# A change to a kernel

A Trainium2 kernel in Tile for eight cores. Each change is traced through the code before it is run; then its result is given, and at the end why.

## The inputs

From the reference program:

~~~python
kernel_name = 'mk_hybrid_d1_jaxref_r8_0824bc'
~~~

The reference program's inputs, by name, type and shape, before any split over the cores:

~~~text
L0_attn_a_x: bfloat16 [1, 1024, 512]
L0_attn_a_wq: bfloat16 [512, 512]
L0_attn_a_wk: bfloat16 [512, 512]
L0_attn_a_wv: bfloat16 [512, 512]
L0_attn_a_wo: bfloat16 [512, 512]
L0_attn_b_Wq: bfloat16 [4096, 512]
L0_attn_b_Wk: bfloat16 [1024, 512]
L0_attn_b_Wv: bfloat16 [1024, 512]
L0_attn_b_Wo: bfloat16 [512, 4096]
L0_attn_b_q_norm_w: bfloat16 [128]
L0_attn_b_k_norm_w: bfloat16 [128]
L0_ffn_W_base: bfloat16 [512, 512]
L0_ffn_b_base: bfloat16 [512]
L0_ffn_W_router: bfloat16 [8, 512]
L0_ffn_lora_A: bfloat16 [8, 16, 512]
L0_ffn_lora_B: bfloat16 [8, 512, 16]
~~~

## The kernel

This version passes the check below. Lines that stand in the diff are not repeated here, as marked.

~~~python
# ... lines 1 to 4 stand in the diff
BF = mybir.dt.bfloat16
F32 = mybir.dt.float32
AF = mybir.ActivationFunctionType
AX = mybir.AxisListType
OP = mybir.AluOpType
G8 = [list(range(8))]
ALL = ("core_a", "core_b", "hbm")
# ... lines 12 to 18 stand in the diff
        "L0_attn_b_Wq": (ALL, None),
        "L0_attn_b_Wk": (ALL, None),
        "L0_attn_b_Wv": (ALL, None),
        "L0_attn_b_Wo": (None, ALL),
    }
def _tables():
    t = np.arange(1024, dtype=np.float64).reshape(8, 128).T
    trig = np.concatenate([np.cos(t), np.sin(t)], axis=1).astype(np.float32)
    u = np.arange(1024)[None, :] - 896 - np.arange(128)[:, None]
    rel = np.where(u <= 0, -u.astype(np.float32), np.float32(-NEG)).astype(np.float32)
    start = 2 ** (-(2 ** (-(math.log2(32) - 3))))
    sl = np.array([start * start**i for i in range(32)], dtype=np.float32)
# ... lines 31 to 37 stand in the diff
    out = outs[0]
    trig_np, rel_np, slopes_np, packed_np = _tables()
    trig_d = nc.inline_tensor(trig_np, name="trig")
    rel_d = nc.inline_tensor(rel_np, name="rel")
    slopes_d = nc.inline_tensor(slopes_np, name="slopes")
# ... lines 43 to 48 stand in the diff
        def big():
# ... lines 50 to 100 stand in the diff
        mhalf = cst.tile([128, 8], F32, name="mhalf")
# ... lines 102 to 320 stand in the diff
        VB = cst.tile([128, 8, 128], BF, name="VB")
        Ob = cst.tile([128, 8, 512], BF, name="Ob")
# ... lines 323 to 329 stand in the diff
            for c in range(4):
                nc.tensor.matmul(pq[:, 512:768], lhsT=xj[:, c, :], rhs=wkvT[:, c, :], start=c == 0, stop=c == 3)
            sq = wrk.tile([128, 5, 128], F32, name="sq", tag="sq")
            nc.scalar.activation(sq[:].rearrange("p a b -> p (a b)"), pq[:, 0:640], AF.Square)
            ss = wrk.tile([128, 5], F32, name="ss", tag="ss")
            nc.vector.reduce_sum(ss[:], sq[:], axis=AX.X)
            nc.vector.tensor_scalar(ss[:], ss[:], 1.0 / 128.0, 1e-6, OP.mult, OP.add)
            ri = wrk.tile([128, 5], F32, name="ri", tag="ri")
            nc.gpsimd.tensor_tensor(ri[:], ss[:], mhalf[:, 0:5], OP.pow)
            qk = wrk.tile([128, 5, 128], BF, name="qkn", tag="qkn")
            nc.vector.tensor_mul(qk[:], pq[:, 0:640].rearrange("p (a b) -> p a b", a=5), ri[:].unsqueeze(2).to_broadcast([128, 5, 128]))
            nc.scalar.copy(VB[:, j, :], pq[:, 640:768])
            pt = mid([128, 5, 128], BF)
            for i in range(5):
                nc.tensor.transpose(pt[:, i, :], qk[:, i, :], ident)
            nc.scalar.copy(QB[:, j], pt[:, 0:4, :])
# ... lines 346 to 352 stand in the diff
                for k0 in range(0, n, 512):
                    k1 = min(k0 + 512, n)
                    nc.tensor.matmul(S[:, k0:k1], lhsT=QB[:, j, h, :], rhs=KB[:, k0:k1], start=True, stop=True)
                sb = wrk.tile([128, 1024], F32, name="sb", tag="sb")
                nm = wrk.tile([128, 1], F32, name="nmb", tag="nmb", bufs=4)
# ... lines 358 to 367 stand in the diff
            rec = wrk.tile([128, 4], F32, name="recb", tag="recb")
            nc.vector.reciprocal(rec[:], sums[:])
            on = wrk.tile([128, 4, 128], BF, name="on", tag="on")
# ... lines 371 to 377 stand in the diff
        for j in range(8):
            project_b(j)
# ... lines 380 to 392 stand in the diff
            cc.wait_inc(cc.sems[0], n, acquire=[RF[:]])
        ov = out[0].rearrange("(j r p) f -> j p r f", j=8, r=8)
        for j in range(8):
            nc.sync.dma_start(out=ov[j], in_=RF[16 * j:16 * j + 16])
~~~

## The check

Each version is built for the chip and then run in the instruction-level simulator with its race detector on. The run must end, and the outputs must be finite and agree with the reference within bounds. A version can fail by a data race, a semaphore race, a deadlock, NaN or inf, wrong values, a read of memory that it has not written, or a refusal by the build. The simulator fills memory that was never written with NaN and refuses most reads of bytes that still belong to an earlier tile. Tile gives a tile its slot at its first write; tiles of one tag take their slots in the order in which the code first writes them, while other ready work may be reordered; a deadlock over slots is found when the kernel is built.

## Change 1, to the kernel above

~~~diff
--- before.py
+++ after.py
@@ -1,4 +1,5 @@
 import math
+import ml_dtypes
 import numpy as np
 import concourse.bass as bass
 from concourse import mybir
@@ -12,7 +13,6 @@
 NEG = -1e30
 def input_shard_spec():
     return {
-        "L0_attn_a_x": (None, ALL, None),
         "L0_attn_a_wq": (ALL, None),
         "L0_attn_a_wk": (ALL, None),
         "L0_attn_a_wv": (ALL, None),
@@ -31,7 +31,7 @@
     slopes = np.broadcast_to(sl.reshape(8, 1, 4), (8, 128, 4)).copy()
     i = np.arange(128)
     mask_q = np.where(i[None, :] <= i[:, None], 0.0, NEG).astype(np.float32)
-    packed = np.concatenate([np.eye(128, dtype=np.float32), mask_q, mask_q.T], axis=1)
+    packed = np.concatenate([np.eye(128, dtype=np.float32), mask_q, mask_q.T], axis=1).astype(ml_dtypes.bfloat16)
     return trig, rel, slopes, packed
 def kernel(tc, ins, outs):
     nc = tc.nc
@@ -43,6 +43,7 @@
     packed_d = nc.inline_tensor(packed_np, name="packed")
     from contextlib import ExitStack
     with ExitStack() as es:
+        es.enter_context(tc.manual_schedule())
         cst = es.enter_context(tc.sbuf_pool(name="cst", bufs=1))
         wrk = es.enter_context(tc.sbuf_pool(name="wrk", bufs=2))
         ps = es.enter_context(tc.psum_pool(name="ps", bufs=1))
@@ -50,51 +51,58 @@
             return ps.tile([128, 1024], F32, name="big", tag="big", bufs=2)
         def mid(shape, dt):
             return ps.tile(shape, dt, name="mid", tag="mid", bufs=2)
-        def otile(shape):
-            return ps.tile(shape, F32, name="otile", tag="otile", bufs=1)
         def misc(shape, dt):
-            return ps.tile(shape, dt, name="misc", tag="misc", bufs=1)
-        xn = cst.tile([128, 512], BF, name="xn")
-        nc.sync.dma_start(out=xn[:], in_=ins["L0_attn_a_x"][0])
-        packf = cst.tile([128, 384], F32, name="packf")
-        nc.scalar.dma_start(out=packf[:], in_=packed_d[:, :])
+            return ps.tile(shape, dt, name="misc", tag="misc", bufs=2)
+        x_in = ins["L0_attn_a_x"][0]
+        xn = cst.tile([128, 8, 512], BF, name="xn")
+        packb = cst.tile([128, 384], BF, name="packb")
         wqk = cst.tile([128, 512], BF, name="wqk")
         wv = cst.tile([64, 512], BF, name="wv")
+        trig = cst.tile([128, 2, 8], F32, name="trig_s")
+        nc.sync.dma_start(out=xn[:, 0, :], in_=x_in[0:128])
+        nc.scalar.dma_start(out=packb[:], in_=packed_d[:, :])
         nc.sync.dma_start(out=wqk[0:64], in_=ins["L0_attn_a_wq"][:, :])
-        nc.sync.dma_start(out=wqk[64:128], in_=ins["L0_attn_a_wk"][:, :])
+        nc.scalar.dma_start(out=wqk[64:128], in_=ins["L0_attn_a_wk"][:, :])
         nc.sync.dma_start(out=wv[:], in_=ins["L0_attn_a_wv"][:, :])
-        trig = cst.tile([128, 2, 8], F32, name="trig_s")
-        nc.sync.dma_start(out=trig[:].rearrange("p a b -> p (a b)"), in_=trig_d[:, :])
-        def load4(name, src, eng):
-            t = cst.tile([128, 4, 512], BF, name=name)
-            eng.dma_start(out=t[:], in_=src[:, :].rearrange("(a p) c -> p a c", p=128))
+        nc.scalar.dma_start(out=trig[:].rearrange("p a b -> p (a b)"), in_=trig_d[:, :])
+        nc.sync.dma_start(out=xn[:, 1, :], in_=x_in[128:256])
+        xT = cst.tile([128, 4, 1024], BF, name="xT")
+        for c in range(4):
+            nc.sync.dma_start_transpose(out=xT[:, c, 256:1024], in_=x_in[256:1024, 128 * c:128 * c + 128])
+        nc.sync.dma_start(out=xn[:, 2:4, :], in_=x_in[256:512].rearrange("(j p) c -> p j c", p=128))
+        nc.sync.dma_start(out=xn[:, 4:8, :], in_=x_in[512:1024].rearrange("(j p) c -> p j c", p=128))
+        def weight_T(name, src, rows=512):
+            t = cst.tile([128, 4, rows], BF, name=name)
+            for c in range(4):
+                nc.sync.dma_start_transpose(out=t[:, c, :], in_=src[:, 128 * c:128 * c + 128])
             return t
-        wo_n = load4("wo_n", ins["L0_attn_a_wo"], nc.sync)
-        wb_n = load4("wb_n", ins["L0_ffn_W_base"], nc.sync)
+        woT = weight_T("woT", ins["L0_attn_a_wo"])
+        wbT = weight_T("wbT", ins["L0_ffn_W_base"])
+        wqT = weight_T("wqT", ins["L0_attn_b_Wq"])
+        wobT = weight_T("wobT", ins["L0_attn_b_Wo"])
         la_n = cst.tile([128, 512], BF, name="la_n")
         nc.sync.dma_start(out=la_n[:], in_=ins["L0_ffn_lora_A"][:, :, :].rearrange("e r d -> (e r) d"))
         wr_n = cst.tile([8, 512], BF, name="wr_n")
         nc.sync.dma_start(out=wr_n[:], in_=ins["L0_ffn_W_router"][:, :])
-        lb_n = cst.tile([128, 4, 8, 16], BF, name="lb_n")
-        for e in range(8):
-            nc.sync.dma_start(out=lb_n[:, :, e, :], in_=ins["L0_ffn_lora_B"][e].rearrange("(a p) r -> p a r", p=128))
-        bb = cst.tile([1, 512], BF, name="bb")
-        nc.sync.dma_start(out=bb[:], in_=ins["L0_ffn_b_base"][:].unsqueeze(0))
-        wq_n = load4("wq_n", ins["L0_attn_b_Wq"], nc.sync)
+        lb_n = cst.tile([128, 8, 4, 16], BF, name="lb_n")
+        nc.sync.dma_start(out=lb_n[:].rearrange("p e a r -> p (e a) r"), in_=ins["L0_ffn_lora_B"][:, :, :].rearrange("e (a p) r -> p (e a) r", p=128))
         wkv_n = cst.tile([128, 2, 512], BF, name="wkv_n")
         nc.sync.dma_start(out=wkv_n[:, 0, :], in_=ins["L0_attn_b_Wk"][:, :])
         nc.sync.dma_start(out=wkv_n[:, 1, :], in_=ins["L0_attn_b_Wv"][:, :])
-        wob_n = load4("wob_n", ins["L0_attn_b_Wo"], nc.sync)
+        bb = cst.tile([1, 512], BF, name="bb")
+        nc.sync.dma_start(out=bb[:], in_=ins["L0_ffn_b_base"][:].unsqueeze(0))
         nw = cst.tile([128, 2], BF, name="nw")
         nc.sync.dma_start(out=nw[:, 0:1], in_=ins["L0_attn_b_q_norm_w"][:].unsqueeze(1))
         nc.sync.dma_start(out=nw[:, 1:2], in_=ins["L0_attn_b_k_norm_w"][:].unsqueeze(1))
         rel = cst.tile([128, 1024], F32, name="rel_s")
         nc.sync.dma_start(out=rel[:], in_=rel_d[:, :])
         pid = nc.sync.partition_id()
+        XR = cst.tile([128, 512], BF, name="XR")
+        x_rows = x_in.rearrange("(j r p) f -> r j p f", j=8, r=8)[bass.ds(pid, 1)]
+        for j in range(8):
+            nc.sync.dma_start(out=XR[16 * j:16 * j + 16], in_=x_rows[0, j])
         slope = cst.tile([128, 4], F32, name="slope")
         nc.sync.dma_start(out=slope[:], in_=slopes_d[bass.ds(pid, 1), :, :].rearrange("o p f -> (o p) f"))
-        packb = cst.tile([128, 384], BF, name="packb")
-        nc.vector.tensor_copy(packb[:], packf[:])
         ident = packb[:, 0:128]
         mask_q = packb[:, 128:256]
         mask_k = packb[:, 256:384]
@@ -102,219 +110,298 @@
         nc.vector.memset(mhalf[:], -0.5)
         ones = cst.tile([128, 128], BF, name="ones")
         nc.vector.memset(ones[:], 1.0)
+        wsc = cst.tile([128, 1], F32, name="wsc")
+        nc.vector.memset(wsc[0:64], 0.25)
+        nc.vector.memset(wsc[64:128], 1.0)
         stage = []
         for j in range(8):
-            s = cst.tile([128, 2, 4, 32], BF, name=f"stage{j}")
-            nc.gpsimd.memset(s[:], 0.0)
-            nc.gpsimd.memset(s[:, 1, :, 16:17], 1.0)
-            stage.append(s)
+            sg = cst.tile([128, 2, 4, 32], BF, name=f"stage{j}")
+            stage.append(sg)
         vaug = cst.tile([128, 8, 4, 17], BF, name="vaug")
+        def stage_init(j):
+            nc.gpsimd.memset(stage[j][:], 0.0)
+            nc.gpsimd.memset(stage[j][:, 1, :, 16:17], 1.0)
+        stage_init(0)
+        stage_init(1)
         nc.gpsimd.memset(vaug[:], 1.0)
         def evict(dst, src, eng):
             if eng == "a":
                 nc.scalar.copy(dst, src)
             else:
                 nc.vector.tensor_copy(dst, src)
-        def transpose4(dst, src_of, eng, rows=128):
-            pt = misc([128, 4, 128], BF)
-            for i in range(4):
+        def transpose4(dst, src_of, eng, rows=128, n=4):
+            pt = misc([128, n, 128], BF)
+            for i in range(n):
                 nc.tensor.transpose(pt[:, i, 0:rows], src_of(i), ident[0:rows, 0:rows])
             evict(dst, pt[:, :, 0:rows], eng)
-        def rstd_of(dst, var, eps):
-            ve = wrk.tile([128, 1], F32, name="ve", tag="ve")
-            nc.vector.tensor_scalar(ve[:], var, eps, None, OP.add)
-            nc.gpsimd.tensor_tensor(dst, ve[:], mhalf[:, 0:1], OP.pow)
-        def mean_var(src):
-            st = wrk.tile([128, 6], F32, name="bnst", tag="bnst")
-            mv = wrk.tile([128, 2], F32, name="bnmv", tag="bnmv")
-            nc.vector.bn_stats(st[:], src)
-            nc.vector.bn_aggr(mv[:], st[:])
-            return mv
-        pay = cst.tile([128, 516], BF, name="pay")
-        XA = cst.tile([128, 8, 516], BF, name="XA")
-        XR = cst.tile([128, 512], BF, name="XR")
-        R1 = cst.tile([128, 8, 64], BF, name="R1")
-        transpose4(pay[:, 0:512].rearrange("p (a b) -> p a b", a=4), lambda i: xn[:, 128 * i:128 * i + 128], "v")
-        mv = mean_var(xn[:])
-        sp = cst.tile([128, 2], F32, name="sp")
-        nc.vector.tensor_scalar(sp[:, 0:1], mv[:, 0:1], -1.0, None, OP.mult)
-        rstd_of(sp[:, 1:2], mv[:, 1:2], 1e-5)
-        nc.vector.tensor_copy(pay[:, 512:514], sp[:])
-        nc.vector.tensor_sub(pay[:, 514:516], sp[:], pay[:, 512:514])
-        with tc.collective(replica_groups=G8, shared_outs=[XA[:], XR[:]], sems=2) as cc:
-            n = cc.remote_dma_broadcast_einops(XA[:], pay[:], remote_sem=cc.sems[0], repeat="R p f -> S p R f")
-            cc.wait_inc(cc.sems[0], n, acquire=[XA[:]])
-            n = cc.remote_dma_broadcast_einops(XR[:], xn[:], remote_sem=cc.sems[1], rearrange="R (S p) f -> S (R p) f")
-            cc.wait_inc(cc.sems[1], n, acquire=[XR[:]])
-        nc.gpsimd.tensor_scalar(wqk[0:64], wqk[0:64], 0.25, None, OP.mult)
+        def merge(*lists):
+            items = []
+            for n, (steps, lo, hi) in enumerate(lists):
+                for i, f in enumerate(steps):
+                    items.append((lo + (hi - lo) * (i + 0.5) / len(steps), n, i, f))
+            items.sort(key=lambda e: e[:3])
+            for e in items:
+                e[3]()
+        wsum = cst.tile([128, 2], F32, name="wsum")
+        wscr = cst.tile([64, 512], BF, name="wscr")
+        nc.vector.reduce_sum(wsum[:, 0:1], wqk[:], axis=AX.X)
+        nc.scalar.activation(wscr[:], wv[:], AF.Copy, accum_out=wsum[0:64, 1:2])
+        wng = cst.tile([128, 2], F32, name="wng")
+        wqk_c = cst.tile([128, 512], BF, name="wqk_c")
+        wv_c = cst.tile([64, 512], BF, name="wv_c")
+        nc.vector.tensor_scalar(wng[:, 0:1], wsum[:, 0:1], -1.0 / 512, None, OP.mult)
+        nc.vector.tensor_scalar(wqk_c[:], wqk[:], wng[:, 0:1], wsc[:], OP.add, OP.mult)
+        nc.vector.tensor_scalar(wng[0:64, 1:2], wsum[0:64, 1:2], -1.0 / 512, None, OP.mult)
+        nc.vector.tensor_scalar(wv_c[:], wv[:], wng[0:64, 1:2], None, OP.add)
         wqkvT = cst.tile([128, 4, 192], BF, name="wqkvT")
-        transpose4(wqkvT[:, :, 0:128], lambda i: wqk[:, 128 * i:128 * i + 128], "v")
-        transpose4(wqkvT[:, :, 128:192], lambda i: wv[:, 128 * i:128 * i + 128], "a", rows=64)
-        rs_ps = misc([128, 192], F32)
-        for c in range(4):
-            nc.tensor.matmul(rs_ps[:], lhsT=ones[:], rhs=wqkvT[:, c, :], start=c == 0, stop=c == 3)
-        rowsum = cst.tile([128, 192], F32, name="rowsum")
-        nc.vector.tensor_copy(rowsum[:], rs_ps[:])
-        st8 = cst.tile([128, 8, 2], F32, name="st8")
-        nc.vector.tensor_add(st8[:], XA[:, :, 512:514], XA[:, :, 514:516])
-        cs8 = cst.tile([128, 2, 8], F32, name="cs8")
-        for i in range(2):
-            nc.vector.tensor_mul(cs8[:, i, :], trig[:, i, :], st8[:, :, 1])
-        KT = cst.tile([128, 1024], BF, name="KT")
-        QT = cst.tile([128, 8, 128], BF, name="QT")
+        rst = cst.tile([128, 8], F32, name="rst")
+        QKT = cst.tile([128, 2, 1024], BF, name="QKT")
         QT2 = cst.tile([128, 8, 128], BF, name="QT2")
         Oa = cst.tile([128, 8, 64], BF, name="Oa")
+        R1 = cst.tile([128, 8, 64], BF, name="R1")
         def project_a(j):
-            pq = misc([128, 192], F32)
-            for c in range(4):
-                nc.tensor.matmul(pq[:], lhsT=XA[:, j, 128 * c:128 * c + 128], rhs=wqkvT[:, c, :], start=c == 0, stop=c == 3)
-            tmp = wrk.tile([128, 192], F32, name="tmp", tag="tmp")
-            nc.vector.scalar_tensor_tensor(tmp[:], rowsum[:], st8[:, j, 0:1], pq[:], OP.mult, OP.add)
-            A = wrk.tile([128, 8, 8, 2], F32, name="ropeA", tag="ropeA")
-            B = wrk.tile([128, 8, 8, 2], F32, name="ropeB", tag="ropeB")
-            nc.scalar.activation(A[:].rearrange("p a b c -> p (a b c)"), tmp[:, 0:128], AF.Copy, scale=cs8[:, 0, j:j + 1])
-            nc.scalar.activation(B[:].rearrange("p a b c -> p (a b c)"), tmp[:, 0:128], AF.Copy, scale=cs8[:, 1, j:j + 1])
-            nc.scalar.activation(vaug[:, j, :, 0:16], tmp[:, 128:192].rearrange("p (h d) -> p h d", h=4), AF.Copy, scale=st8[:, j, 1:2])
-            sg = stage[j][:].rearrange("p a h d -> p (a h) d")
-            nc.gpsimd.tensor_tensor(sg[:, :, 0:8], A[:, :, :, 0], B[:, :, :, 1], OP.subtract)
-            nc.gpsimd.tensor_tensor(sg[:, :, 8:16], A[:, :, :, 1], B[:, :, :, 0], OP.add)
-            pt = misc([128, 2, 128], BF)
-            for i in range(2):
-                nc.tensor.transpose(pt[:, i, :], stage[j][:, i].rearrange("p h d -> p (h d)"), ident)
-            nc.scalar.copy(QT[:, j, :], pt[:, 0, :])
-            nc.scalar.copy(KT[:, 128 * j:128 * j + 128], pt[:, 1, :])
+            steps = []
+            box = {}
+            def stats():
+                st = wrk.tile([128, 6], F32, name="bnst", tag="bnst")
+                mv = wrk.tile([128, 2], F32, name="bnmv", tag="bnmv")
+                nc.vector.bn_stats(st[:], xn[:, j, :])
+                nc.vector.bn_aggr(mv[:], st[:])
+                ve = wrk.tile([128, 1], F32, name="ve", tag="ve")
+                nc.vector.tensor_scalar(ve[:], mv[:, 1:2], 1e-5, None, OP.add)
+                nc.gpsimd.tensor_tensor(rst[:, j:j + 1], ve[:], mhalf[:, 0:1], OP.pow)
+            def xpose():
+                transpose4(xT[:, :, 128 * j:128 * j + 128], lambda i: xn[:, j, 128 * i:128 * i + 128], "a")
+            def proj():
+                pq = misc([128, 192], F32)
+                for c in range(4):
+                    nc.tensor.matmul(pq[:], lhsT=xT[:, c, 128 * j:128 * j + 128], rhs=wqkvT[:, c, :], start=c == 0, stop=c == 3)
+                tmp = wrk.tile([128, 8, 8, 2], F32, name="tmp", tag="tmp")
+                nc.scalar.activation(tmp[:].rearrange("p a b c -> p (a b c)"), pq[:, 0:128], AF.Copy, scale=rst[:, j:j + 1])
+                nc.scalar.activation(vaug[:, j, :, 0:16], pq[:, 128:192].rearrange("p (h d) -> p h d", h=4), AF.Copy, scale=rst[:, j:j + 1])
+                box["tmp"] = tmp
+            def rope():
+                tmp = box["tmp"]
+                A = wrk.tile([128, 8, 8, 2], F32, name="ropeA", tag="ropeA")
+                B = wrk.tile([128, 8, 8, 2], F32, name="ropeB", tag="ropeB")
+                nc.gpsimd.tensor_scalar(A[:], tmp[:], trig[:, 0, j:j + 1], None, OP.mult)
+                nc.gpsimd.tensor_scalar(B[:], tmp[:], trig[:, 1, j:j + 1], None, OP.mult)
+                sg = stage[j][:].rearrange("p a h d -> p (a h) d")
+                nc.gpsimd.tensor_tensor(sg[:, :, 0:8], A[:, :, :, 0], B[:, :, :, 1], OP.subtract)
+                nc.gpsimd.tensor_tensor(sg[:, :, 8:16], A[:, :, :, 1], B[:, :, :, 0], OP.add)
+            def flip():
+                transpose4(QKT[:, :, 128 * j:128 * j + 128], lambda i: stage[j][:, i].rearrange("p h d -> p (h d)"), "a", n=2)
+            steps.append(stats)
+            if j < 2:
+                steps.append(xpose)
+            else:
+                steps.append(lambda: stage_init(j))
+            nop = lambda: None
+            steps += [proj, rope, nop, nop, nop, flip]
+            return steps
         def max_pass_a(j):
             n = (j + 1) * 128
+            steps = []
+            def pair(hp):
+                S = big()
+                for i in range(2):
+                    h = hp + i
+                    r = slice(32 * h, 32 * h + 16)
+                    nc.tensor.matmul(S[:, 512 * i:512 * i + n], lhsT=QKT[r, 0, 128 * j:128 * j + 128], rhs=QKT[r, 1, 0:n], start=True, stop=True, tile_position=(32 * h, 0))
+                for i in range(2):
+                    nc.tensor.matmul(S[:, 512 * i + n - 128:512 * i + n], lhsT=ident, rhs=mask_q, start=False, stop=True, skip_group_check=True)
+                nc.vector.reduce_max(stage[j][:, 0, hp:hp + 2, 16], S[:].rearrange("p (a b) -> p a b", a=2)[:, :, 0:n], axis=AX.X, negate=True)
+            def single(h):
+                S = big()
+                r = slice(32 * h, 32 * h + 16)
+                nc.tensor.matmul(S[:, 512:n], lhsT=QKT[r, 0, 128 * j:128 * j + 128], rhs=QKT[r, 1, 512:n], start=True, stop=True, tile_position=(32 * h, 0))
+                nc.tensor.matmul(S[:, n - 128:n], lhsT=ident, rhs=mask_q, start=False, stop=True, skip_group_check=True)
+                nc.tensor.matmul(S[:, 0:512], lhsT=QKT[r, 0, 128 * j:128 * j + 128], rhs=QKT[r, 1, 0:512], start=True, stop=True, tile_position=(32 * h, 0))
+                nc.vector.reduce_max(stage[j][:, 0, h, 16:17], S[:, 0:n], axis=AX.X, negate=True)
+            def flip():
+                transpose4(QT2[:, j:j + 1, :], lambda i: stage[j][:, 0].rearrange("p h d -> p (h d)"), "v", n=1)
             if j < 4:
-                for hp in (0, 2):
-                    S = big()
-                    for i in range(2):
-                        h = hp + i
-                        r = slice(32 * h, 32 * h + 16)
-                        nc.tensor.matmul(S[:, 512 * i:512 * i + n], lhsT=QT[r, j, :], rhs=KT[r, 0:n], start=True, stop=True, tile_position=(32 * h, 0))
-                        nc.tensor.matmul(S[:, 512 * i + n - 128:512 * i + n], lhsT=ident, rhs=mask_q, start=False, stop=True, skip_group_check=True)
-                    nc.vector.reduce_max(stage[j][:, 0, hp:hp + 2, 16], S[:].rearrange("p (a b) -> p a b", a=2)[:, :, 0:n], axis=AX.X, negate=True)
+                steps += [lambda: pair(0), lambda: pair(2)]
             else:
-                for h in range(4):
-                    S = big()
-                    r = slice(32 * h, 32 * h + 16)
-                    nc.tensor.matmul(S[:, 512:n], lhsT=QT[r, j, :], rhs=KT[r, 512:n], start=True, stop=True, tile_position=(32 * h, 0))
-                    nc.tensor.matmul(S[:, n - 128:n], lhsT=ident, rhs=mask_q, start=False, stop=True, skip_group_check=True)
-                    nc.tensor.matmul(S[:, 0:512], lhsT=QT[r, j, :], rhs=KT[r, 0:512], start=True, stop=True, tile_position=(32 * h, 0))
-                    nc.vector.reduce_max(stage[j][:, 0, h, 16:17], S[:, 0:n], axis=AX.X, negate=True)
-            pt = misc([128, 128], BF)
-            nc.tensor.transpose(pt[:], stage[j][:, 0].rearrange("p h d -> p (h d)"), ident)
-            nc.scalar.copy(QT2[:, j, :], pt[:])
-        def exp_pass_a(j):
-            O = otile([128, 4, 17])
-            for h in range(4):
-                r = slice(32 * h, 32 * h + 17)
-                PT = wrk.tile([128, 8, 128], BF, name="PTa", tag="PT", bufs=3)
-                for k0 in range(0, j + 1, 4):
-                    k1 = min(k0 + 4, j + 1)
-                    S = mid([128, 4, 128], F32)
-                    for kb in range(k0, k1):
-                        nc.tensor.matmul(S[:, kb - k0, :], lhsT=KT[r, 128 * kb:128 * kb + 128], rhs=QT2[r, j, :], start=True, stop=True, tile_position=(32 * h, 0))
-                        if kb == j:
-                            nc.tensor.matmul(S[:, kb - k0, :], lhsT=ident, rhs=mask_k, start=False, stop=True, skip_group_check=True)
-                    nc.scalar.activation(PT[:, k0:k1, :], S[:, 0:k1 - k0, :], AF.Exp)
-                for kb in range(j + 1):
-                    nc.tensor.matmul(O[:, h, :], lhsT=PT[:, kb, :], rhs=vaug[:, kb, h, :], start=kb == 0, stop=kb == j)
-            rec = wrk.tile([128, 4], F32, name="reca", tag="reca")
-            nc.vector.reciprocal(rec[:], O[:, :, 16])
-            nc.vector.tensor_mul(Oa[:, j, :].rearrange("p (h d) -> p h d", h=4), O[:, :, 0:16], rec[:].unsqueeze(2).to_broadcast([128, 4, 16]))
-        for j in range(8):
-            project_a(j)
-            max_pass_a(j)
-            exp_pass_a(j)
+                steps += [(lambda h=h: single(h)) for h in range(4)]
+            steps.append(flip)
+            return steps
+        def exp_pass_a(j, cc, box):
+            PT = wrk.tile([128, 32, 128], BF, name="PTa", tag="PTa")
+            units = [(h, kb) for h in range(4) for kb in range(j + 1)]
+            steps = []
+            def group(g):
+                S = mid([128, 4, 128], F32)
+                for i, (h, kb) in enumerate(units[4 * g:4 * g + 4]):
+                    r = slice(32 * h, 32 * h + 17)
+                    nc.tensor.matmul(S[:, i, :], lhsT=QKT[r, 1, 128 * kb:128 * kb + 128], rhs=QT2[r, j, :], start=True, stop=True, tile_position=(32 * h, 0))
+                    if kb == j:
+                        nc.tensor.matmul(S[:, i, :], lhsT=ident, rhs=mask_k, start=False, stop=True, skip_group_check=True)
+                nc.scalar.activation(PT[:, 4 * g:4 * g + 4, :], S[:], AF.Exp)
+            def pv(hs):
+                if hs[0] == 0:
+                    box["O"] = misc([128, 4, 17], F32)
+                O = box["O"]
+                for h in hs:
+                    for kb in range(j + 1):
+                        nc.tensor.matmul(O[:, h, :], lhsT=PT[:, h * (j + 1) + kb, :], rhs=vaug[:, kb, h, :], start=kb == 0, stop=kb == j)
+            def norm():
+                O = box["O"]
+                rec = wrk.tile([128, 4], F32, name="reca", tag="reca")
+                nc.vector.reciprocal(rec[:], O[:, :, 16])
+                nc.vector.tensor_mul(Oa[:, j, :].rearrange("p (h d) -> p h d", h=4), O[:, :, 0:16], rec[:].unsqueeze(2).to_broadcast([128, 4, 16]))
+            for g in range(j + 1):
+                steps.append(lambda g=g: group(g))
+            return steps, [lambda: pv([0, 1]), lambda: pv([2, 3]), norm]
+        p0, p1 = project_a(0), project_a(1)
+        p0[0]()
+        transpose4(wqkvT[:, :, 0:128], lambda i: wqk_c[:, 128 * i:128 * i + 128], "v")
+        transpose4(wqkvT[:, :, 128:192], lambda i: wv_c[:, 128 * i:128 * i + 128], "v", rows=64)
+        p0[1]()
+        p1[0]()
+        p0[2]()
+        p0[3]()
+        p1[1]()
+        p1[2]()
+        p1[3]()
+        p0[-1]()
+        for f in max_pass_a(0):
+            f()
+        p1[-1]()
+        tail = []
+        for j in range(8):
+            xs, tl = exp_pass_a(j, None, {})
+            lists = [(xs, 0.0, 1.0)]
+            if j + 1 < 8:
+                lists.append((max_pass_a(j + 1), 0.0, 0.85))
+            if j + 2 < 8:
+                lists.append((project_a(j + 2), 0.0, 1.0))
+            if tail:
+                lists.append((tail, 0.1, 0.6))
+            merge(*lists)
+            tail = tl
+        for f in tail:
+            f()
         def scatter(dst, src_of, rest):
             with tc.collective(replica_groups=G8, shared_outs=[dst[:]], sems=1) as cc:
                 tot = 0
                 for j in range(8):
                     tot += cc.remote_dma_broadcast_einops(dst[16 * j:16 * j + 16], src_of(j), remote_sem=cc.sems[0], rearrange="R (S p) f -> S p R f")
                 cc.wait_inc(cc.sems[0], tot, acquire=[dst[:]])
+        guard = [woT, wbT, wqT, wobT]
+        for i, t in enumerate(guard):
+            nc.gpsimd.tensor_copy(R1[:, 0, 4 * i:4 * i + 4], t[:, :, 0])
         scatter(R1, lambda j: Oa[:, j, :], None)
-        def transpose_weight(name, src, eng):
-            t = cst.tile([128, 4, 512], BF, name=name)
-            for c in range(4):
-                transpose4(t[:, c, :].rearrange("p (a b) -> p a b", a=4), lambda i: src[:, i, 128 * c:128 * c + 128], eng[c % len(eng)])
-            return t
-        woT = transpose_weight("woT", wo_n, "av")
-        wbT = transpose_weight("wbT", wb_n, "av")
         arT = cst.tile([128, 4, 136], BF, name="arT")
         transpose4(arT[:, :, 0:128], lambda i: la_n[:, 128 * i:128 * i + 128], "v")
         transpose4(arT[:, :, 128:136], lambda i: wr_n[:, 128 * i:128 * i + 128], "v", rows=8)
+        lbc = cst.tile([128, 4, 8, 16], BF, name="lbc")
+        nc.vector.tensor_copy(lbc[:], lb_n[:].rearrange("p e a r -> p a e r"))
         lbT = cst.tile([128, 512], BF, name="lbT")
-        transpose4(lbT[:].rearrange("p (a b) -> p a b", a=4), lambda i: lb_n[:, i].rearrange("p e r -> p (e r)"), "a")
-        wqT = transpose_weight("wqT", wq_n, "av")
+        transpose4(lbT[:].rearrange("p (a b) -> p a b", a=4), lambda i: lbc[:, i].rearrange("p e r -> p (e r)"), "a")
         wkvT = cst.tile([128, 4, 256], BF, name="wkvT")
         for i in range(2):
             transpose4(wkvT[:, :, 128 * i:128 * i + 128], lambda c: wkv_n[:, i, 128 * c:128 * c + 128], "av"[i])
-        wobT = transpose_weight("wobT", wob_n, "av")
+        bbp = misc([128, 512], F32)
+        nc.tensor.matmul(bbp[:], lhsT=ones[0:1, :], rhs=bb[:], start=True, stop=True)
+        bbc = cst.tile([128, 512], F32, name="bbc")
+        nc.scalar.copy(bbc[:], bbp[:])
         wqk_s = cst.tile([128, 1], F32, name="wqk_s")
         nc.vector.tensor_mul(wqk_s[:], nw[:, 0:1], nw[:, 1:2])
         nc.vector.tensor_scalar(wqk_s[:], wqk_s[:], -1.0 / math.sqrt(128.0), None, OP.mult)
         tab = []
-        for h in range(4):
-            t = cst.tile([128, 1024], F32, name=f"tab{h}")
-            nc.gpsimd.tensor_scalar(t[:], rel[:], slope[:, h:h + 1], None, OP.mult)
-            tab.append(t)
-        def layer_norm_T(x, dst):
-            mv = mean_var(x[:])
+        def make_tabs():
+            for h in range(4):
+                t = cst.tile([128, 1024], F32, name=f"tab{h}")
+                if h % 2:
+                    nc.scalar.activation(t[:], rel[:], AF.Copy, scale=slope[:, h:h + 1])
+                else:
+                    nc.vector.tensor_scalar(t[:], rel[:], slope[:, h:h + 1], None, OP.mult)
+                tab.append(t)
+        def centre(x, sm, out):
+            mn = wrk.tile([128, 1], F32, name="mn", tag="mn")
+            nc.vector.tensor_scalar(mn[:], sm[:], -1.0 / 512, None, OP.mult)
+            scr = wrk.tile([128, 512], BF, name="scr", tag="scr")
+            vs = wrk.tile([128, 1], F32, name="vs", tag="vs")
+            nc.scalar.activation(scr[:], x[:], AF.Square, bias=mn[:], accum_out=vs[:])
+            if out is not None:
+                nc.vector.tensor_scalar(out[:], x[:], mn[:], None, OP.add)
+            ve = wrk.tile([128, 1], F32, name="ve", tag="ve")
+            nc.vector.tensor_scalar(ve[:], vs[:], 1.0 / 512, 1e-5, OP.mult, OP.add)
             rs = wrk.tile([128, 1], F32, name="rs", tag="rs")
-            rstd_of(rs[:], mv[:, 1:2], 1e-5)
-            xh = wrk.tile([128, 512], BF, name="xh", tag="xh")
-            nc.vector.tensor_scalar(xh[:], x[:], mv[:, 0:1], rs[:], OP.subtract, OP.mult)
-            transpose4(dst, lambda i: xh[:, 128 * i:128 * i + 128], "v")
-        def ffn(x, dst):
-            xT = wrk.tile([128, 4, 128], BF, name="xT", tag="xT")
-            layer_norm_T(x, xT[:])
+            nc.gpsimd.tensor_tensor(rs[:], ve[:], mhalf[:, 0:1], OP.pow)
+            return mn, rs
+        def flip4(dst, src):
+            for i, eng in ((0, "v"), (2, "a")):
+                pt = misc([128, 2, 128], BF)
+                for k in range(2):
+                    nc.tensor.transpose(pt[:, k, :], src[:, 128 * (i + k):128 * (i + k) + 128], ident)
+                evict(dst[:, i:i + 2, :], pt[:], eng)
+        def ffn(x, sm, dst, dsum):
+            xc = wrk.tile([128, 512], BF, name="xc", tag="xh")
+            mn = wrk.tile([128, 1], F32, name="mn", tag="mn")
+            nc.vector.tensor_scalar(mn[:], sm[:], -1.0 / 512, None, OP.mult)
+            nc.vector.tensor_scalar(xc[:], x[:], mn[:], None, OP.add)
+            scr = wrk.tile([128, 512], BF, name="scr", tag="scr")
+            vs = wrk.tile([128, 1], F32, name="vs", tag="vs")
+            nc.scalar.activation(scr[:], x[:], AF.Square, bias=mn[:], accum_out=vs[:])
+            xcT = wrk.tile([128, 4, 128], BF, name="xcT", tag="xcT")
+            flip4(xcT[:], xc)
+            ve = wrk.tile([128, 1], F32, name="ve", tag="ve")
+            nc.vector.tensor_scalar(ve[:], vs[:], 1.0 / 512, 1e-5, OP.mult, OP.add)
+            rs = wrk.tile([128, 1], F32, name="rs", tag="rs")
+            nc.gpsimd.tensor_tensor(rs[:], ve[:], mhalf[:, 0:1], OP.pow)
+            xb = wrk.tile([128, 512], F32, name="xb", tag="xb")
+            nc.gpsimd.tensor_tensor(xb[:], x[:], bbc[:], OP.add)
             hr = mid([128, 136], F32)
             for c in range(4):
-                nc.tensor.matmul(hr[:], lhsT=xT[:, c, :], rhs=arT[:, c, :], start=c == 0, stop=c == 3)
-            y = otile([128, 512])
-            nc.tensor.matmul(y[:], lhsT=ones[0:1, :], rhs=bb[:], start=True, stop=False)
+                nc.tensor.matmul(hr[:], lhsT=xcT[:, c, :], rhs=arT[:, c, :], start=c == 0, stop=c == 3)
+            y = mid([128, 512], F32)
             for c in range(4):
-                nc.tensor.matmul(y[:], lhsT=xT[:, c, :], rhs=wbT[:, c, :], start=False, stop=False)
-            lg = wrk.tile([128, 8], F32, name="lg", tag="lg")
-            nc.vector.tensor_copy(lg[:], hr[:, 128:136])
+                nc.tensor.matmul(y[:], lhsT=xcT[:, c, :], rhs=wbT[:, c, :], start=c == 0, stop=False)
             mx = wrk.tile([128, 8], F32, name="mx", tag="mx")
-            nc.vector.max(mx[:], lg[:])
-            nm = wrk.tile([128, 1], F32, name="nm", tag="nm")
-            nc.vector.tensor_scalar(nm[:], mx[:, 0:1], -1.0, None, OP.mult)
-            ex = wrk.tile([128, 8], F32, name="ex", tag="ex")
-            nc.scalar.activation(ex[:], lg[:], AF.Exp, bias=nm[:])
+            nc.vector.max(mx[:], hr[:, 128:136])
+            ts = wrk.tile([128, 1], F32, name="ts", tag="ts")
+            nc.vector.scalar_tensor_tensor(ts[:], mx[:, 0:1], mx[:, 1:2], rs[:], OP.add, OP.mult)
+            nb = wrk.tile([128, 1], F32, name="nb", tag="nb")
+            nc.vector.tensor_scalar(nb[:], ts[:], -0.5, None, OP.mult)
+            th = wrk.tile([128, 8], F32, name="th", tag="th")
+            nc.scalar.activation(th[:], hr[:, 128:136], AF.Tanh, scale=rs[:], bias=nb[:])
             sel = wrk.tile([128, 8], F32, name="sel", tag="sel")
-            sm = wrk.tile([128, 1], F32, name="sm", tag="sm")
-            nc.vector.scalar_tensor_tensor(sel[:], lg[:], mx[:, 1:2], ex[:], OP.is_ge, OP.mult, accum_out=sm[:])
-            rc = wrk.tile([128, 1], F32, name="rc", tag="rc")
-            nc.vector.reciprocal(rc[:], sm[:])
+            nc.vector.tensor_scalar(sel[:], hr[:, 128:136], mx[:, 1:2], None, OP.is_ge)
             gate = wrk.tile([128, 8], F32, name="gate", tag="gate")
-            nc.vector.tensor_scalar(gate[:], sel[:], rc[:], 2.0, OP.mult, OP.mult)
+            nc.vector.scalar_tensor_tensor(gate[:], th[:], 1.0, sel[:], OP.add, OP.mult)
             hg = wrk.tile([128, 8, 16], BF, name="hg", tag="hg")
             nc.vector.tensor_mul(hg[:], hr[:, 0:128].rearrange("p (e r) -> p e r", e=8), gate[:].unsqueeze(2).to_broadcast([128, 8, 16]))
-            pt = misc([128, 128], BF)
-            nc.tensor.transpose(pt[:], hg[:].rearrange("p e r -> p (e r)"), ident)
-            hT = wrk.tile([128, 128], BF, name="hT", tag="hT")
-            nc.scalar.copy(hT[:], pt[:])
-            nc.tensor.matmul(y[:], lhsT=hT[:], rhs=lbT[:], start=False, stop=True)
-            nc.vector.tensor_add(dst, y[:], x[:])
+            hT = wrk.tile([128, 1, 128], BF, name="hT", tag="hT")
+            transpose4(hT[:], lambda i: hg[:].rearrange("p e r -> p (e r)"), "v", n=1)
+            nc.tensor.matmul(y[:], lhsT=hT[:, 0, :], rhs=lbT[:], start=False, stop=True)
+            if dsum is None:
+                nc.vector.scalar_tensor_tensor(dst, y[:], rs[:], xb[:], OP.mult, OP.add)
+            else:
+                nc.vector.scalar_tensor_tensor(dst, y[:], rs[:], xb[:], OP.mult, OP.add, accum_out=dsum)
         aT = cst.tile([128, 4, 128], BF, name="aT")
         R1f = R1[:].rearrange("p a b -> p (a b)")
-        transpose4(aT[:], lambda i: R1f[:, 128 * i:128 * i + 128], "v")
-        y = otile([128, 512])
+        flip4(aT[:], R1f)
+        y = mid([128, 512], F32)
         for c in range(4):
             nc.tensor.matmul(y[:], lhsT=aT[:, c, :], rhs=woT[:, c, :], start=c == 0, stop=c == 3)
         x1 = cst.tile([128, 512], F32, name="x1")
-        nc.vector.tensor_add(x1[:], y[:], XR[:])
+        sm1 = cst.tile([128, 1], F32, name="sm1")
+        nc.vector.scalar_tensor_tensor(x1[:], y[:], 1.0, XR[:], OP.mult, OP.add, accum_out=sm1[:])
         x2 = cst.tile([128, 512], F32, name="x2")
-        ffn(x1, x2[:])
+        sm2 = cst.tile([128, 1], F32, name="sm2")
+        ffn(x1, sm1, x2[:], sm2[:])
         pay2 = cst.tile([128, 4, 128], BF, name="pay2")
-        layer_norm_T(x2, pay2[:])
+        mn, rs = centre(x2, sm2, None)
+        xh = wrk.tile([128, 512], BF, name="xh", tag="xh")
+        nc.vector.tensor_scalar(xh[:], x2[:], mn[:], rs[:], OP.add, OP.mult)
+        flip4(pay2[:], xh)
         XT = cst.tile([128, 8, 512], BF, name="XT")
         with tc.collective(replica_groups=G8, shared_outs=[XT[:]], sems=1) as cc:
             n = cc.remote_dma_broadcast_einops(XT[:], pay2[:].rearrange("p a b -> p (a b)"), remote_sem=cc.sems[0], repeat="R p f -> S p R f")
             cc.wait_inc(cc.sems[0], n, acquire=[XT[:]])
+        make_tabs()
         XTv = XT[:].rearrange("c r (k j p) -> c k j r p", k=4, j=8)
         QB = cst.tile([128, 8, 4, 128], BF, name="QB")
         KB = cst.tile([128, 1024], BF, name="KB")
@@ -323,7 +410,7 @@
         R3 = cst.tile([128, 8, 512], BF, name="R3")
         def project_b(j):
             xj = wrk.tile([128, 4, 128], BF, name="xj", tag="xj")
-            nc.vector.tensor_copy(xj[:].rearrange("c k (r p) -> c k r p", r=8), XTv[:, :, j])
+            nc.gpsimd.tensor_copy(xj[:].rearrange("c k (r p) -> c k r p", r=8), XTv[:, :, j])
             pq = big()
             for c in range(4):
                 nc.tensor.matmul(pq[:, 0:512], lhsT=xj[:, c, :], rhs=wqT[:, c, :], start=c == 0, stop=c == 3)
@@ -346,7 +433,7 @@
             nc.vector.tensor_scalar(KB[:, 128 * j:128 * j + 128], pt[:, 4, :], wqk_s[:], None, OP.mult)
         def attend_b(j):
             n = (j + 1) * 128
-            O = otile([128, 4, 128])
+            O = mid([128, 4, 128], F32)
             sums = wrk.tile([128, 4], F32, name="sums", tag="sums")
             for h in range(4):
                 S = big()
@@ -358,10 +445,10 @@
                 nc.vector.tensor_tensor_reduce(sb[:, 0:n], S[:, 0:n], tab[h][:, 1024 - n:1024], 1.0, 3e38, OP.add, OP.min, accum_out=nm[:])
                 P = wrk.tile([128, 1024], BF, name="Pb", tag="Pb")
                 nc.scalar.activation(P[:, 0:n], sb[:, 0:n], AF.Exp, scale=-1.0, bias=nm[:], accum_out=sums[:, h:h + 1])
-                pt = mid([128, 8, 128], BF)
+                pt = misc([128, 8, 128], BF)
                 for kb in range(j + 1):
                     nc.tensor.transpose(pt[:, kb, :], P[:, 128 * kb:128 * kb + 128], ident)
-                PT = wrk.tile([128, 8, 128], BF, name="PTb", tag="PT", bufs=3)
+                PT = wrk.tile([128, 8, 128], BF, name="PTb", tag="PTb", bufs=3)
                 evict(PT[:, 0:j + 1, :], pt[:, 0:j + 1, :], "av"[h % 2])
                 for kb in range(j + 1):
                     nc.tensor.matmul(O[:, h, :], lhsT=PT[:, kb, :], rhs=VB[:, kb, :], start=kb == 0, stop=kb == j)
@@ -371,7 +458,7 @@
             nc.vector.tensor_mul(on[:], O[:], rec[:].unsqueeze(2).to_broadcast([128, 4, 128]))
             oT = wrk.tile([128, 4, 128], BF, name="oT", tag="oT")
             transpose4(oT[:], lambda i: on[:, i, :], "v")
-            yb = misc([128, 512], F32)
+            yb = mid([128, 512], F32)
             for h in range(4):
                 nc.tensor.matmul(yb[:], lhsT=oT[:, h, :], rhs=wobT[:, h, :], start=h == 0, stop=h == 3)
             nc.scalar.copy(Ob[:, j, :], yb[:])
@@ -380,13 +467,14 @@
         for j in range(8):
             attend_b(j)
         scatter(R3, lambda j: Ob[:, j, :], None)
-        y = otile([128, 512])
+        y = mid([128, 512], F32)
         for r in range(8):
             nc.tensor.matmul(y[:], lhsT=ident, rhs=R3[:, r, :], start=r == 0, stop=r == 7)
         x3 = cst.tile([128, 512], F32, name="x3")
-        nc.vector.tensor_add(x3[:], y[:], x2[:])
+        sm3 = cst.tile([128, 1], F32, name="sm3")
+        nc.vector.scalar_tensor_tensor(x3[:], y[:], 1.0, x2[:], OP.mult, OP.add, accum_out=sm3[:])
         x4 = cst.tile([128, 512], BF, name="x4")
-        ffn(x3, x4[:])
+        ffn(x3, sm3, x4[:], None)
         RF = cst.tile([128, 8, 512], BF, name="RF")
         with tc.collective(replica_groups=G8, shared_outs=[RF[:]], sems=1) as cc:
             n = cc.remote_dma_broadcast_einops(RF[:], x4[:], remote_sem=cc.sems[0], repeat="R p f -> S p R f")
~~~

### Trace

1. Diff in order.
 - `packed` becomes bf16 and loads straight into `packb`. The x shard entry goes, and `manual_schedule` is entered.
 - PSUM tags: `otile` goes, `misc` gets 2 slots.
 - x is read whole into `xn[128,8,512]`. `xT` gets rows 256 up by DMA transpose, and four weights arrive the same way.
 - `lb_n` is relaid, and `XR` comes from DRAM by core id.
 - LayerNorm mean moves into centred weights `wqk_c`, `wv_c`. The first collective is removed.
 - Attention a is split into step lists joined by `merge`. `QKT` replaces `QT`/`KT`, and `PTa` holds 32 blocks.
 - `guard` copies into `R1`. `lbc`, `bbc` and `make_tabs` are new, and the ffn is rewritten with tanh.
 - attend_b swaps `mid` and `misc`. `x3` gets a sum output.

2. PSUM: `big` 2 x 4 KiB, `mid` 2 x 2 KiB, `misc` 2 x 2 KiB makes 16 KiB, all eight banks exactly. The largest misc tile is `[128, 8, 128]` bf16 = 2048 B, one bank. It fits. SBUF grows by several tiles of 4 to 8 KiB while XA, the natural-layout weights and others leave; the printed tiles stay below 208 KiB.

3. Does `XR` hold the same rows? The old einops put row 128R + 16S + p at partition 16R + p on core S. The new `"(j r p) f -> r j p f"` at r = pid, piece j, gives row 128j + 16*pid + p at partition 16j + p. Equal for j = 0, 3, 7. The residual therefore keeps its rows.

4. Transposed loads. `xT[:, c, 256:1024]` takes a [768,128] source, bf16, SBUF destination, sync queue, multiple of 16 rows, byte offset 512. Columns 0:256 come from `xpose` for j = 0, 1. For weights, old element (p, c, 128a+q) was src[128a+q, 128c+p]; the new one is the same. All transposes are on sync, one stream, so the Trainium skill's "DMA: Bandwidth & Descriptors" warning about two transposing streams does not apply.

5. Transposes beside remote writes can hang. `guard` copies `t[:, :, 0]`, one column from each of the four c pieces, so every weight transpose must land before the GpSimd copies end. These copies write `R1`, the `shared_outs` of the first collective. Could a peer write into R1 before the local copy? The collective takes `dst[:]` as a shared output, so its ready signal follows local accesses to it. The xT transposes are consumed by projections that feed `Oa`, which is the scatter source.

6. Centred weights: sum (x-m)w = sum x(w - mean w). `wng = -wsum/512`; `wqk_c = (wqk + wng) * wsc`, 0.25 for q rows 0:64 and 1.0 for k rows 64:128. Both pointer scalars are F32. `wsum[64:128,1]` is never written; it is read only as `wsum[0:64, 1:2]`. Then scale `rst` gives rstd, and trig multiplies after. It matches the old formula.

7. Start-up order: `p0[0]` stats, weight transposes, `p0[1]` xpose, `p0[2]` proj, `p0[3]` rope, `p0[-1]` flip. List length 8 puts flip at index 7. Stages 0 and 1 are set early, and later stages by the `stage_init(j)` step before rope. The flip reads all 128 stage columns, all memset. No NaN source here.

8. `merge` at j = 0: exp 0, max 1, project 2. exp 0 needs QT2[0], from `max_pass_a(0)` before; max 1 needs QKT block 1, from `p1[-1]`. At j = 3: max 4 needs project 4, which ran in merge 2. At j = 7: exp 7 and tail 6, with max 7 done in merge 6. Sort keys (position, n, i) are unique, so functions are never compared.

9. Can `misc` slots lock up? `O` is first written in `pv([0, 1])` and released after `norm`, with at most one projection tile between. That tile is opened and evicted inside one step, so with O in one slot it can use the second, whose readers are earlier in order. Slots come from a free pool, so a strict alternation is not what the scheduler does. PTa with 2 slots: when j starts writing, PT of j-2 has been read by its tail in merge j-1. No cycle.

10. Exp groups mix heads in one bank. For j = 0 the units are (0,0),(1,0),(2,0),(3,0), row tiles 0, 32, 64, 96, all into one `mid` bank. "PSUM — Partial Sum Buffer" says different row tiles must not write one bank at once, and queue order alone does not keep them apart. Is there something between? A head's last unit has kb == j, which issues `lhsT=ident, rhs=mask_k` over all 128 rows. For j = 1 the first group is (0,0),(0,1)+mask,(1,0),(1,1)+mask. For j = 2, group 0 is (0,0),(0,1),(0,2)+mask,(1,0). Every head change within a group has a full-array matmul, which overlaps both row groups. Thus h is ordered before the mask and the mask before h+1. A checker that ignores this chain would object, but the array's overlap closes it.

11. Accumulation there: each start=True clears the bank's bits, not data; the mask follows its own unit at once while that unit's bits are set. In `pair`, the two score matmuls go to columns 0 and 512, different banks, and masks follow per bank. In `single` for j = 4, n = 640, bank 1 gets 512:640 and its mask before bank 0 starts. Correct.

12. PT index: group g writes 4g..4g+3, unit h*(j+1)+kb; pv reads the same. At j = 7, 8 groups fill 32 blocks. Good.

13. ffn: with raw logits l, tanh(rs*l - rs(l1+l2)/2) at l1 is tanh(rs(l1-l2)/2), so 1+tanh = 2*softmax over two, the old factor 2.0. The rank test uses raw l with rs > 0. Output `y*rs + xb`, bias in `bbc`, x included. `sm` sums come from accum_out, add as the old softmax sum showed. GpSimd touches only `x`, `bbc`, `xb`, `ve`, `mhalf`, `rs`, none in PSUM. `hr` and `y` fill both mid slots; no third opens before release.

14. `lb_n`: e stride 8192 = 4 * 2048, so (e a) merges; `lbc` restores a,e,r. In attend_b, `O` and `yb` are the mid pair and pt sits in misc; two slots suffice. `tab` is filled by `make_tabs()` before `attend_b`. The GpSimd copy for xj is SBUF to SBUF. The old `otile`, `mean_var` and `rstd_of` callers are all replaced in the printed lines.

15. Weighing: no certain fault found. The riskiest new access is the shared bank across row tiles in `group`, closed by the `if kb == j` mask matmul; next is the guard write into R1, closed by `shared_outs=[dst[:]]`. The forecast is a pass, with a remaining doubt on a race report for the row tiles.

Verdict before the run: it passes the check (chance of passing: 74 in 100).

### Result

The version failed with a data race.

~~~text
concourse.bass_interp.WorkerRaceCondition: Worker process crashed during simulation: 1 (exit code 1), 2 (exit code 1), 3 (exit code 1), 4 (exit code 1), 5 (exit code 1), 6 (exit code 1), 7 (exit code 1), 8 (exit code 1)
Worker 1 raised bass_rust.PsumBankConflict: PSUM bank conflict (core 0): PE WRITE(mid_336) and the earlier PE WRITE(mid_336) both use PSUM bank 6, partitions 0-31, and nothing orders them: the earlier instruction is PE instruction #100 and engine PE is only synchronized with PE instructions through #74. PSUM collision: two Tensor Engine matmuls from different row tiles (stationary operands at SBUF partitions 0 and 32, tiling mode 32x128) write the same PSUM bank quadrant (partitions 0-127 and 0-127) without ordering. The PE array runs different row tiles of one tiling mode concurrently; on trn [cut]
Prior Instruction I-337 :  PE Matmult out=[dt.float32@mid_336_set:[[512, 128], [1, 128]]] in=[dt.bfloat16@QT2_208_set:[[1024, 17], [1, 128]], dt.bfloat16@QKT_207_set+1024:[[2048, 17], [1, 128]]] start_tensor_calc=True stop_tensor_calc=True tile_size=(32, 128) tile_position=(0, 0) ldweights=False  layer=timed_kernel
Current Instruction I-339 :  PE Matmult out=[dt.float32@mid_336_set+128:[[512, 128], [1, 128]]] in=[dt.bfloat16@QT2_208_set+32768:[[1024, 17], [1, 128]], dt.bfloat16@QKT_207_set+66560:[[2048, 17], [1, 128]]] start_tensor_calc=True stop_tensor_calc=True tile_size=(32, 128) tile_position=(32, 0) ldweights=False  layer=timed_kernel
Prior Instruction Traceback:
File "kernel.py", line 281, in kernel
merge(*lists)
File "kernel.py", line 144, in merge
e[3]()
File "kernel.py", line 254, in <lambda>
steps.append(lambda g=g: group(g))
File "kernel.py", line 237, in group
nc.tensor.mat
~~~

## Trying a fix

Step 10 names the hazard but wrongly calls it closed. I-337 and I-339 write `mid_336`, columns 0 and 128, bank 6, from row tiles 0 and 32. QKT offsets 1024 and 66560 = 32 * 2048 + 1024 mark heads 0 and 1 at kb = 0, so this is `group` 0 of j = 0. The mask matmul comes between them, yet the message finds PE synchronized only through #74, before #100; Tile adds nothing beyond queue order between these PE accesses to one bank of `mid_336`. Flattening `units` over heads set this off. Each head needs its own `mid` tile: two live tiles have different banks, and slot reuse waits for the Exp read. Splitting `units` does this and keeps the step lists. `pair` and `single` already give each head separate banks. The message's tail is cut.

~~~diff
--- before.py
+++ after.py
@@ -229,14 +229,16 @@
         def exp_pass_a(j, cc, box):
             PT = wrk.tile([128, 32, 128], BF, name="PTa", tag="PTa")
-            units = [(h, kb) for h in range(4) for kb in range(j + 1)]
+            units = [[(h, kb) for kb in range(k0, min(k0 + 4, j + 1))] for h in range(4) for k0 in range(0, j + 1, 4)]
             steps = []
             def group(g):
                 S = mid([128, 4, 128], F32)
-                for i, (h, kb) in enumerate(units[4 * g:4 * g + 4]):
+                n = len(units[g])
+                u0 = units[g][0][0] * (j + 1) + units[g][0][1]
+                for i, (h, kb) in enumerate(units[g]):
                     r = slice(32 * h, 32 * h + 17)
                     nc.tensor.matmul(S[:, i, :], lhsT=QKT[r, 1, 128 * kb:128 * kb + 128], rhs=QT2[r, j, :], start=True, stop=True, tile_position=(32 * h, 0))
                     if kb == j:
                         nc.tensor.matmul(S[:, i, :], lhsT=ident, rhs=mask_k, start=False, stop=True, skip_group_check=True)
-                nc.scalar.activation(PT[:, 4 * g:4 * g + 4, :], S[:], AF.Exp)
+                nc.scalar.activation(PT[:, u0:u0 + n, :], S[:, 0:n, :], AF.Exp)
             def pv(hs):
                 if hs[0] == 0:
@@ -251,5 +253,5 @@
                 nc.vector.reciprocal(rec[:], O[:, :, 16])
                 nc.vector.tensor_mul(Oa[:, j, :].rearrange("p (h d) -> p h d", h=4), O[:, :, 0:16], rec[:].unsqueeze(2).to_broadcast([128, 4, 16]))
-            for g in range(j + 1):
+            for g in range(len(units)):
                 steps.append(lambda g=g: group(g))
             return steps, [lambda: pv([0, 1]), lambda: pv([2, 3]), norm]
~~~

Every `mid` tile now holds one head, as in the version that passed, and the Exp reads only the `n` written blocks, so no NaN enters. Groups number 4 for j below 4 and 8 from j = 4; `PT` blocks still match `pv`. The order of `misc` tiles in `merge` does not depend on the group count, so no slot cycle is added. A later fault that this early race hid remains the main doubt. Chance of passing: 77 in 100.

The patched version passed the check.

The pass confirms that separating heads by tile removes the reported conflict; the patched version was not run on a chip. It cures the fault and gives up part of the packing: 48 Exp groups over all j against 36. "Every `mid` tile now holds one head" is too wide: it is true of the `S` tiles in `group`, while `attend_b` still opens `O = mid([128, 4, 128], F32)` for four heads.

## Why change 1 failed

The deciding rule is in "PSUM — Partial Sum Buffer" of the Trainium skill: different row tiles may not write one bank at once, and software must synchronise them. Before the change, `S` was opened inside `for h in range(4)`, so another head reached the same slot only after the ACT `Exp` had read it.

Chip: unclear. The page measured error 1004 for such writes at four or more columns, and silently wrong sums at one or two. Whether a 128-row matmul between them separates them was not run.

The trace in hindsight. Step 10 went wrong. It found the bank, the row tiles and the page's warning, and then closed on "the array's overlap closes it". It assumed that the mask matmul, overlapping both row groups, orders h before h+1. The PSUM page asks for software synchronisation, and between these two TensorE accesses to one bank of `mid_336` Tile gives queue order and nothing more.

The printed code already showed the contrast: the new `pair` keeps its two heads at `512 * i`, in separate banks, while `group` mixes heads. The step even wrote that a checker ignoring the chain would object, and step 15 repeated that the mask matmul closes the shared bank and kept the report only as a doubt. Step 10's count, that every head change within a group has a mask matmul before it, is right, but the detector does not take that matmul as an order.

To carry over. When a regrouping puts matmuls of one tiling mode with different row `tile_position` values into one PSUM bank and quadrant, look for a semaphore-backed order or an explicit drain between them; an intervening full-array matmul on the same queue did not count as one here.
